# Recommendation tower: embedding gather, pairwise field dots, three-layer perceptron

A Trainium2 kernel in raw Bass, and a series of changes to it. Each change is traced through the code, then its result is given.

The kernel handles 512 samples in four blocks of 128. Each block gathers 32 groups of embedding rows, and the tensor engine takes them in 16 pairs. It transposes each pair into PSUM, the scalar and vector engines split it into a rounded part and a rest in `split`, and `dots` multiplies the parts into `dots_ps`. `halve` and `spread` combine each quad of groups into `z`, and every octet of groups then passes through `octet_parts`, `octet_fold` and `relu_folded` into `h1`, followed by `second_layer` and `output`. The tensor, vector and scalar engines run a step loop with the same index k, the last block has its own ending, which takes the final quad through `whole` and `spread_whole` instead, and counting semaphores such as `rest_set`, `z_set`, `folded` and `parts_done` order everything.

## The inputs

The reference program's inputs, by name, type and shape:

~~~text
dense_ctx: float32 [512, 16]
ids: int32 [512, 32]
tbl_0: float32 [12500, 256]
tbl_1: float32 [1250, 256]
tbl_2: float32 [1000, 256]
tbl_3: float32 [12500, 256]
tbl_4: float32 [1250, 256]
tbl_5: float32 [1000, 256]
tbl_6: float32 [12500, 256]
tbl_7: float32 [1250, 256]
tbl_8: float32 [1250, 256]
tbl_9: float32 [1000, 256]
tbl_10: float32 [1250, 256]
tbl_11: float32 [1250, 256]
tbl_12: float32 [1250, 256]
tbl_13: float32 [1000, 256]
tbl_14: float32 [1000, 256]
tbl_15: float32 [1250, 256]
tbl_16: float32 [1250, 256]
tbl_17: float32 [12500, 256]
tbl_18: float32 [12500, 256]
tbl_19: float32 [12500, 256]
tbl_20: float32 [1000, 256]
tbl_21: float32 [1000, 256]
tbl_22: float32 [1000, 256]
tbl_23: float32 [1250, 256]
tbl_24: float32 [1000, 256]
tbl_25: float32 [1250, 256]
tbl_26: float32 [1000, 256]
tbl_27: float32 [1250, 256]
tbl_28: float32 [1250, 256]
tbl_29: float32 [1000, 256]
tbl_30: float32 [1250, 256]
tbl_31: float32 [1000, 256]
W_top1: float32 [512, 512]
b_top1: float32 [512]
W_top2: float32 [512, 256]
b_top2: float32 [256]
W_top3: float32 [256, 1]
~~~

## The kernel

This version passes the check below.

~~~python
import concourse.bass as bass
from concourse import mybir
from contextlib import ExitStack
FIELDS = 32
DIM = 256
BATCH = 512
CONTEXT = 16
HIDDEN1 = 512
HIDDEN2 = 256
P = 128
LANES = P // FIELDS
HALVES = DIM // P
BLOCK = P
GROUPS = BLOCK // LANES
BLOCKS = BATCH // BLOCK
PAIR = 2
PAIRS = GROUPS // PAIR
QUAD = 4
QUADS = GROUPS // QUAD
PER_QUAD = QUAD // PAIR
OCTET = 8
OCTETS = GROUPS // OCTET
PER_OCTET = OCTET // PAIR
COLS = FIELDS // (P // FIELDS)
N1 = HIDDEN1 // P
N2 = HIDDEN2 // P
SPLIT_BUFS = 4
REFILL = GROUPS // 2
PART = LANES * OCTET
PARTS = P // PART
NARROW = HIDDEN1 // 2
FIRST_PARTS = PER_OCTET + 2
W1_LOADS = 4
def dlrm_tower(nc, ids, tables, context_t, w1, w1c, b1, w2, b2, w3, out):
    fp32 = mybir.dt.float32
    int32 = mybir.dt.int32
    ALU = mybir.AluOpType
    ACT = mybir.ActivationFunctionType
    ctx = ExitStack()
    with ctx:
        def sb(name, shape, dt=fp32):
            return ctx.enter_context(nc.sbuf_tensor(name, shape, dt))
        def ps(name, shape):
            return ctx.enter_context(nc.psum_tensor(name, shape, fp32))
        def sem(name):
            return ctx.enter_context(nc.semaphore(name))
        ids_sb = sb("ids_sb", [P, 1 + BLOCKS * GROUPS], int32)
        rows_now = [sb(f"rows_now{half}", [P, REFILL], int32) for half in range(2)]
        ident = sb("ident", [P, P])
        emb = sb("emb", [P, GROUPS, DIM])
        split = sb("split", [P, SPLIT_BUFS, PAIR, HALVES, 2, P], mybir.dt.float32r)
        whole = sb("whole", [P, QUAD, HALVES, P])
        halved = sb("halved", [P, 2, QUAD, FIELDS])
        z = sb("z", [P, COLS, BLOCK])
        w1_sb = sb("w1_sb", [P, COLS, HIDDEN1])
        w1c_sb = sb("w1c_sb", [CONTEXT, HIDDEN1])
        w2_sb = sb("w2_sb", [P, N1, HIDDEN2])
        w3_sb = sb("w3_sb", [P, N2])
        b1_sb = sb("b1_sb", [P, N1])
        b2_sb = sb("b2_sb", [P, N2])
        context_sb = sb("context_sb", [CONTEXT, BATCH])
        context_now = sb("context_now", [CONTEXT, BLOCK])
        fold = sb("fold", [P, PART])
        parts = [sb(f"parts{i}", [P, 2, NARROW]) for i in range(2)]
        h1 = sb("h1", [P, N1, BLOCK])
        h2 = sb("h2", [P, N2, BLOCK])
        y = sb("y", [1, BATCH])
        turned_ps = [ps("turned_ps0", [P, PAIR, HALVES, P]), ps("turned_ps1", [P, PAIR, HALVES, P])]
        dots_ps = [ps(f"dots_ps{i}", [P, QUAD, 2, P]) for i in range(2)]
        tail_ps = [ps(f"tail_ps{i}", [P, 512]) for i in range(2)]
        parts_ps = [tail_ps[i][:, 0:NARROW] for i in range(2)]
        folded_ps = [tail_ps[n // 2][:, NARROW + (n % 2) * PART:NARROW + (n % 2 + 1) * PART] for n in range(N1)]
        late_folded_ps = [dots_ps[0][:, n, 0, 0:PART] for n in range(N1)]
        h2_ps = [tail_ps[m][:, 0:BLOCK] for m in range(N2)]
        y_ps = tail_ps[1][0:1, BLOCK:2 * BLOCK]
        ids_in = sem("ids_in")
        refilled = [sem("refilled0"), sem("refilled1")]
        ident_zero = sem("ident_zero")
        ident_set = sem("ident_set")
        gathered = [sem(f"gathered{s}") for s in range(GROUPS)]
        w1_in = sem("w1_in")
        w1c_in = sem("w1c_in")
        w2_in = sem("w2_in")
        w3_in = sem("w3_in")
        b1_in = sem("b1_in")
        b2_in = sem("b2_in")
        context_in = sem("context_in")
        context_set = sem("context_set")
        transposed = sem("transposed")
        rounded = sem("rounded")
        rest_set = sem("rest_set")
        dotted = sem("dotted")
        halved_set = sem("halved_set")
        z_set = sem("z_set")
        z_act = sem("z_act")
        whole_set = sem("whole_set")
        h2_done = sem("h2_done")
        h2_dve = sem("h2_dve")
        h2_act = sem("h2_act")
        y_done = sem("y_done")
        fold_set = sem("fold_set")
        parts_done = sem("parts_done")
        parts_set = [sem(f"parts_set{i}") for i in range(2)]
        folded = [sem(f"folded{i}") for i in range(2)]
        folded_dve = sem("folded_dve")
        folded_act = sem("folded_act")
        y_copied = sem("y_copied")
        stored = sem("stored")
        block = ctx.enter_context(nc.Block())
        @block.sync
        def _(sp):
            sp.dma_start(ids_sb[:, :], ids).then_inc(ids_in, 16)
            sp.dma_start(b1_sb[:, :], b1).then_inc(b1_in, 16)
            sp.dma_start(b2_sb[:, :], b2).then_inc(b2_in, 16)
            sp.dma_start(w3_sb[:, :], w3).then_inc(w3_in, 16)
            sp.dma_start(context_sb[:, :], context_t).then_inc(context_in, 16)
            sp.dma_start(w1c_sb[:, :], w1c).then_inc(w1c_in, 16)
            for i in range(W1_LOADS):
                sp.wait_ge(gathered[PAIR * (i + 1)], 16)
                planes = slice(i * COLS // W1_LOADS, (i + 1) * COLS // W1_LOADS)
                sp.dma_start(w1_sb[:, planes, :], w1[:, planes, :]).then_inc(w1_in, 16)
            sp.wait_ge(gathered[PAIR * (W1_LOADS + 1)], 16)
            sp.dma_start(w2_sb[:, :, :], w2.rearrange("(k p) m -> p k m", p=P)).then_inc(w2_in, 16)
            sp.wait_ge(y_copied, BLOCKS)
            sp.dma_start(out, y[:, :]).then_inc(stored, 16)
            sp.wait_ge(stored, 16)
        @block.gpsimd
        def _(pool):
            def gather(s):
                pool.indirect_dma_start(
                    emb[:, s, :], None, tables,
                    bass.IndirectOffsetOnAxis(ap=rows_now[s // REFILL][:, s % REFILL:s % REFILL + 1], axis=0),
                ).then_inc(gathered[s], 16)
            pool.memset(ident[:, :], 0.0).then_inc(ident_zero, 1)
            pool.wait_ge(ident_zero, 1)
            pool.affine_select(out=ident[:, :], in_=ident[:, :], compare_op=ALU.not_equal, fill=1.0,
                               base=0, pattern=[[-1, P]], channel_multiplier=1).then_inc(ident_set, 1)
            for s in range(GROUPS):
                if s % REFILL == 0:
                    pool.wait_ge(refilled[s // REFILL], 1)
                gather(s)
            with pool.Fori(1, BLOCKS) as t:
                for s in range(GROUPS):
                    if s % REFILL == 0:
                        pool.wait_ge(refilled[s // REFILL], t + 1)
                    if s % PAIR == 0:
                        pool.wait_ge(transposed, PAIRS * t + (s // PAIR + 1 - PAIRS))
                    if s % PAIR == 0:
                        pool.nop(nofuse=True)
                    gather(s)
        LAYER2 = FIRST_PARTS - 1
        OUTPUT = LAYER2 + PER_OCTET
        def octet_due(k, offset):
            q, rest = divmod(k - FIRST_PARTS - offset, PER_OCTET)
            return (None, None) if rest else (q % OCTETS, 1 if q < 0 else 0)
        def due(k, offset, first, last):
            q, back = octet_due(k, offset)
            if q is None or k == PAIRS or (first and back) or (last and not back and q >= 2):
                return []
            return [(q, back)]
        def samples(t):
            return slice(t * BLOCK, (t + 1) * BLOCK) if isinstance(t, int) else bass.ds(t * BLOCK, BLOCK)
        def spread_whole(halve, lanes):
            octet, place = divmod((QUADS - 1) * QUAD, OCTET)
            for lane in lanes:
                at_z = octet * PART + lane * OCTET + place
                for c in range(P // FIELDS):
                    at = lane * FIELDS + c * COLS
                    dst = z[c * FIELDS:(c + 1) * FIELDS, :, at_z:at_z + QUAD]
                    done = halve(dst.rearrange("p j g -> p g j"),
                                 dots_ps[(QUADS - 1) % 2][lane * FIELDS:(lane + 1) * FIELDS, :, 0, at:at + COLS])
            return done
        @block.tensor
        def _(pe):
            def transposes(k, t, first=False):
                for g in range(PAIR):
                    pe.wait_ge(gathered[PAIR * k + g], 16 * t + 16)
                    if g == 0 and not (first and k < 2):
                        pe.wait_ge(rest_set, PAIRS * t + (k - 1))
                    for h in range(HALVES):
                        done = nc.tensor.transpose(turned_ps[k % 2][:, g, h, :],
                                                   emb[:, PAIR * k + g, h * P:(h + 1) * P], ident[:, :])
                done.then_inc(transposed, 1)
            def dots(k, t, first_block=False):
                q, first = divmod(PAIR * k, QUAD)
                pe.wait_ge(rest_set, PAIRS * t + (k + 1))
                if first == 0 and not (first_block and q < 2):
                    pe.wait_ge(z_set, QUADS * t + (q - 1))
                for g in range(PAIR):
                    for h in range(HALVES):
                        parts_of_x = split[:, k % SPLIT_BUFS, g, h, :, :]
                        done = nc.tensor.matmul(dots_ps[q % 2][:, first + g, :, :], parts_of_x[:, 0, :],
                                                parts_of_x, start=(h == 0), stop=(h == HALVES - 1))
                done.then_inc(dotted, 1)
            def whole_dots(groups):
                for g in groups:
                    for h in range(HALVES):
                        x = whole[:, g, h, :]
                        done = nc.tensor.matmul(dots_ps[(QUADS - 1) % 2][:, g, 0, :], x, x,
                                                start=(h == 0), stop=(h == HALVES - 1))
                return done
            def octet_parts(q, i, t, first=False, elsewhere=False):
                if i == 0:
                    pe.wait_ge(z_set, QUADS * t + (QUADS // OCTETS) * (q + 1))
                if q == 0 and i == 0:
                    pe.wait_ge(context_set, t + 1)
                if not (first and q == 0):
                    pe.wait_ge(parts_set[i], OCTETS * t + q)
                    if not elsewhere:
                        pe.wait_ge((folded_dve, folded_act)[i], OCTETS * t + q)
                if q == 0 and not first:
                    pe.wait_ge((h2_dve, h2_act)[i], t)
                if q == 1 and i == 1 and not first:
                    pe.wait_ge(y_copied, t)
                for jj in range(COLS // PARTS):
                    for c in range(PARTS):
                        j = c * (COLS // PARTS) + jj
                        done = nc.tensor.matmul(parts_ps[i][c * PART:(c + 1) * PART, :],
                                                z[:, j, q * PART:(q + 1) * PART],
                                                w1_sb[:, j, i * NARROW:(i + 1) * NARROW],
                                                start=(jj == 0), stop=(jj == COLS // PARTS - 1))
                    for c in range(PARTS if jj == 0 else 0):
                        units = NARROW // PARTS
                        nc.tensor.matmul(parts_ps[i][c * PART:(c + 1) * PART, c * units:(c + 1) * units],
                                         context_now[:, q * PART:(q + 1) * PART],
                                         w1c_sb[:, i * NARROW + c * units:i * NARROW + (c + 1) * units],
                                         start=False, stop=False, skip_group_check=True)
                done.then_inc(parts_done, 1)
            def octet_fold(q, i, t, to=folded_ps):
                pe.wait_ge(parts_set[i], OCTETS * t + (q + 1))
                for n in range(i * N1 // 2, (i + 1) * N1 // 2):
                    done = nc.tensor.matmul(to[n], parts[i][:, q % 2, n % 2 * P:(n % 2 + 1) * P], fold[:, :],
                                            start=True, stop=True)
                done.then_inc(folded[i], 1)
            def second_layer(of):
                pe.wait_ge(folded_dve, OCTETS * of + OCTETS)
                for m in range(N2):
                    for n in range(N1):
                        if m == 0 and n == N1 // 2:
                            pe.wait_ge(folded_act, OCTETS * of + OCTETS)
                        done = nc.tensor.matmul(h2_ps[m], w2_sb[:, n, m * P:(m + 1) * P], h1[:, n, :],
                                                start=(n == 0), stop=(n == N1 - 1))
                    done.then_inc(h2_done, 1)
            def output(of):
                pe.wait_ge(h2_dve, of + 1)
                pe.wait_ge(h2_act, of + 1)
                for m in range(N2):
                    done = nc.tensor.matmul(y_ps, w3_sb[:, m:m + 1], h2[:, m, :],
                                            start=(m == 0), stop=(m == N2 - 1))
                done.then_inc(y_done, 1)
            def block_of(t, steps=PAIRS, first=False, last=False):
                for k in range(steps):
                    transposes(k, t, first)
                    if k:
                        dots(k - 1, t, first)
                    elif not first:
                        dots(PAIRS - 1, t - 1)
                    if first and k == FIRST_PARTS:
                        pe.wait_ge(fold_set, 1)
                        pe.wait_ge(w1_in, 16 * W1_LOADS)
                        pe.wait_ge(w1c_in, 16)
                    for q, back in due(k, 0, first, last):
                        octet_parts(q, 0, t - back, first)
                    for q, back in due(k, 1, first, last):
                        octet_parts(q, 1, t - back, first)
                        octet_fold(q, 0, t - back)
                    for q, back in due(k, 2, first, last):
                        octet_fold(q, 1, t - back)
                    if k == LAYER2 and not first:
                        second_layer(t - 1)
                    if k == OUTPUT and not first:
                        pe.wait_ge(folded_act, OCTETS * t + 1)
                        output(t - 1)
            def whole_transposes(g, bank):
                for h in range(HALVES):
                    done = nc.tensor.transpose(turned_ps[bank][:, g % PAIR, h, :],
                                               emb[:, GROUPS - QUAD + g, h * P:(h + 1) * P], ident[:, :])
                done.then_inc(transposed, 1)
            pe.wait_ge(ident_set, 1)
            block_of(0, first=True)
            pe.wait_ge(w2_in, 16)
            pe.wait_ge(w3_in, 16)
            with pe.Fori(1, BLOCKS - 1) as t:
                block_of(t)
            t = BLOCKS - 1
            block_of(t, PAIRS - 3, last=True)
            transposes(PAIRS - 3, t)
            dots(PAIRS - 4, t)
            octet_parts(2, 0, t)
            transposes(PAIRS - 2, t)
            dots(PAIRS - 3, t)
            pe.wait_ge(gathered[GROUPS - 2], 16 * BLOCKS)
            pe.wait_ge(rest_set, PAIRS * t + (PAIRS - 2))
            whole_transposes(2, 1)
            pe.wait_ge(whole_set, 1)
            pe.wait_ge(z_set, QUADS * BLOCKS - 2)
            whole_dots((0, 1)).then_inc(dotted, 1)
            pe.wait_ge(gathered[GROUPS - 1], 16 * BLOCKS)
            whole_transposes(3, 0)
            pe.wait_ge(whole_set, 2)
            whole_dots((2,))
            pe.wait_ge(whole_set, 3)
            whole_dots((3,)).then_inc(dotted, 1)
            octet_parts(2, 1, t)
            pe.wait_ge(z_set, QUADS * BLOCKS - 1)
            octet_fold(2, 0, t, late_folded_ps)
            pe.wait_ge(z_act, 1)
            octet_parts(3, 0, t, elsewhere=True)
            octet_parts(3, 1, t, elsewhere=True)
            octet_fold(2, 1, t, late_folded_ps)
            octet_fold(3, 0, t)
            octet_fold(3, 1, t)
            second_layer(t)
            output(t)
        @block.vector
        def _(dve):
            def columns(at):
                return slice(at, at + REFILL) if isinstance(at, int) else bass.ds(at, REFILL)
            def refill(half, at):
                nc.vector.tensor_scalar(rows_now[half][:, :], ids_sb[:, at], ids_sb[:, 0:1], None,
                                        ALU.add).then_inc(refilled[half], 1)
            def spread(q, t, lanes, first=False):
                octet, place = divmod(q * QUAD, OCTET)
                if 0 in lanes:
                    dve.wait_ge(halved_set, QUADS * t + (q + 1))
                    if place == 0 and not first:
                        dve.wait_ge(parts_done, 2 * OCTETS * t + (2 * (octet + 1) - 2 * OCTETS))
                for lane in lanes:
                    at_z = octet * PART + lane * OCTET + place
                    for c in range(P // FIELDS):
                        at = lane * FIELDS + c * COLS
                        of_lane = slice(lane * FIELDS, (lane + 1) * FIELDS)
                        dst = z[c * FIELDS:(c + 1) * FIELDS, :, at_z:at_z + QUAD]
                        done = nc.vector.tensor_tensor(dst.rearrange("p j g -> p g j"),
                                                       dots_ps[q % 2][of_lane, :, 1, at:at + COLS],
                                                       halved[of_lane, q % 2, :, c * COLS:(c + 1) * COLS], ALU.add)
                if LANES - 1 in lanes:
                    done.then_inc(z_set, 1)
            def relu(dst, src, bias):
                return nc.vector.tensor_scalar(dst, src, bias, 0.0, ALU.add, ALU.max)
            def copy_parts(q, t):
                dve.wait_ge(parts_done, 2 * OCTETS * t + (2 * q + 1))
                nc.vector.tensor_copy(parts[0][:, q % 2, :], parts_ps[0]).then_inc(parts_set[0], 1)
            def relu_folded(q, t, first=False, src=folded_ps):
                dve.wait_ge(folded[0], OCTETS * t + (q + 1))
                if q == 0 and not first:
                    dve.wait_ge(h2_done, N2 * t)
                for n in range(N1 // 2):
                    done = relu(h1[:, n, q * PART:(q + 1) * PART], src[n], b1_sb[:, n:n + 1])
                done.then_inc(folded_dve, 1)
            def relu_second(t):
                dve.wait_ge(h2_done, N2 * t + 1)
                relu(h2[:, 0, :], h2_ps[0], b2_sb[:, 0:1]).then_inc(h2_dve, 1)
            def copy_y(t):
                dve.wait_ge(y_done, t + 1)
                nc.vector.tensor_copy(y[:, samples(t)], y_ps).then_inc(y_copied, 1)
            def set_context(t, first):
                if first:
                    dve.wait_ge(context_in, 16)
                else:
                    dve.wait_ge(parts_done, 2 * OCTETS * t)
                nc.vector.tensor_copy(context_now[:, :], context_sb[:, samples(t)]).then_inc(context_set, 1)
            def layers_step(k, t, first, last):
                for q, back in due(k, 1, first, last):
                    copy_parts(q, t - back)
                for q, back in due(k, 2, first, last):
                    relu_folded(q, t - back, first)
                if k == LAYER2 + 1 and not first:
                    relu_second(t - 1)
                if k == OUTPUT + 1 and not first:
                    copy_y(t - 1)
            def block_of(t, steps=PAIRS, first=False, last=False):
                for k in range(steps):
                    if k == PAIRS // 2 + 1 and not last:
                        refill(0, columns(t * GROUPS + (1 + GROUPS)))
                    layers_step(k, t, first, last)
                    if k == LAYER2:
                        set_context(t, first)
                    dve.wait_ge(rounded, PAIRS * t + (k + 1))
                    parts_of_x = split[:, k % SPLIT_BUFS, :, :, :, :]
                    nc.vector.tensor_tensor(parts_of_x[:, :, :, 1, :], turned_ps[k % 2][:, :, :, :],
                                            parts_of_x[:, :, :, 0, :].bitcast(fp32),
                                            ALU.subtract).then_inc(rest_set, 1)
                    if k == PAIRS - 1 and not last:
                        refill(1, columns(t * GROUPS + (1 + GROUPS + REFILL)))
                    q, second = divmod(k - PER_QUAD, PER_QUAD)
                    lanes = range(second * LANES // 2, (second + 1) * LANES // 2)
                    if last and k == steps - 2:
                        lanes = range(LANES)
                    if q >= 0:
                        if not (last and k == steps - 1):
                            spread(q, t, lanes, first)
                    elif not first:
                        spread(QUADS - 1, t - 1, lanes, first)
            dve.wait_ge(ids_in, 16)
            refill(0, columns(1))
            refill(1, columns(1 + REFILL))
            dve.wait_ge(ident_set, 1)
            nc.vector.tensor_reduce(fold[:, :], ident[:, :].rearrange("p (c s) -> p s c", c=PARTS),
                                    mybir.AxisListType.X, ALU.add).then_inc(fold_set, 1)
            dve.wait_ge(b1_in, 16)
            dve.wait_ge(b2_in, 16)
            block_of(0, first=True)
            with dve.Fori(1, BLOCKS - 1) as t:
                block_of(t)
            t = BLOCKS - 1
            block_of(t, PAIRS - 2, last=True)
            copy_parts(2, t)
            spread(QUADS - 2, t, range(LANES))
            dve.wait_ge(dotted, PAIRS * BLOCKS)
            spread_whole(lambda dst, src: nc.vector.tensor_scalar(dst, src, 0.5, None, ALU.mult),
                         range(LANES // 2)).then_inc(z_set, 1)
            relu_folded(2, t, src=late_folded_ps)
            copy_parts(3, t)
            relu_folded(3, t)
            relu_second(t)
            copy_y(t)
        @block.scalar
        def _(act):
            def relu(dst, src, bias):
                return nc.scalar.activation(dst, src, ACT.Relu, bias=bias)
            def copy_parts(q, t):
                act.wait_ge(parts_done, 2 * OCTETS * t + (2 * q + 2))
                nc.scalar.copy(parts[1][:, q % 2, :], parts_ps[1]).then_inc(parts_set[1], 1)
            def relu_folded(q, t, first=False, src=folded_ps):
                act.wait_ge(folded[1], OCTETS * t + (q + 1))
                if q == 0 and not first:
                    act.wait_ge(h2_done, N2 * t)
                for n in range(N1 // 2, N1):
                    done = relu(h1[:, n, q * PART:(q + 1) * PART], src[n], b1_sb[:, n:n + 1])
                done.then_inc(folded_act, 1)
            def relu_second(t):
                act.wait_ge(h2_done, N2 * t + 2)
                relu(h2[:, 1, :], h2_ps[1], b2_sb[:, 1:2]).then_inc(h2_act, 1)
            def layers_step(k, t, first, last):
                for q, back in due(k, 2, first, last):
                    copy_parts(q, t - back)
                for q, back in due(k, 3, first, last):
                    relu_folded(q, t - back, first)
                if k == LAYER2 + 1 and not first:
                    relu_second(t - 1)
            def halve(q, t, first=False):
                act.wait_ge(dotted, PAIRS * t + PER_QUAD * (q + 1))
                if not (first and q < 2):
                    act.wait_ge(z_set, QUADS * t + (q - 1))
                for lane in range(LANES):
                    of_lane = slice(lane * FIELDS, (lane + 1) * FIELDS)
                    done = nc.scalar.activation(halved[of_lane, q % 2, :, :], dots_ps[q % 2][of_lane, :, 0, of_lane],
                                                ACT.Copy, scale=0.5)
                done.then_inc(halved_set, 1)
            def block_of(t, steps=PAIRS, first=False, last=False):
                for k in range(steps):
                    layers_step(k, t, first, last)
                    act.wait_ge(transposed, PAIRS * t + (k + 1))
                    if not (first and k < SPLIT_BUFS):
                        act.wait_ge(dotted, PAIRS * t + (k - SPLIT_BUFS + 1))
                    nc.scalar.copy(split[:, k % SPLIT_BUFS, :, :, 0, :], turned_ps[k % 2][:, :, :, :])\
                        .then_inc(rounded, 1)
                    if k % PER_QUAD == 0:
                        if k:
                            halve(k // PER_QUAD - 1, t, first)
                        elif not first:
                            halve(QUADS - 1, t - 1)
            def copy_whole(groups, bank, count):
                act.wait_ge(transposed, count)
                at = groups[0] % PAIR
                nc.scalar.copy(whole[:, groups[0]:groups[0] + len(groups), :, :],
                               turned_ps[bank][:, at:at + len(groups), :, :]).then_inc(whole_set, 1)
            act.wait_ge(b1_in, 16)
            act.wait_ge(b2_in, 16)
            block_of(0, first=True)
            with act.Fori(1, BLOCKS - 1) as t:
                block_of(t)
            t = BLOCKS - 1
            block_of(t, PAIRS - 2, last=True)
            copy_whole((0, 1), 0, PAIRS * BLOCKS - 1)
            halve(QUADS - 2, t)
            copy_whole((2,), 1, PAIRS * BLOCKS)
            copy_whole((3,), 0, PAIRS * BLOCKS + 1)
            act.wait_ge(dotted, PAIRS * BLOCKS)
            spread_whole(lambda dst, src: nc.scalar.activation(dst, src, ACT.Copy, scale=0.5),
                         range(LANES // 2, LANES)).then_inc(z_act, 1)
            copy_parts(2, t)
            copy_parts(3, t)
            relu_folded(2, t, src=late_folded_ps)
            relu_folded(3, t)
            relu_second(t)
def _pair_rows():
    import numpy as np
    at = -np.ones((P, COLS), np.int64)
    i, j = np.triu_indices(FIELDS, k=1)
    at[(j // COLS) * FIELDS + i, j % COLS] = np.arange(len(i))
    at[(i // COLS) * FIELDS + j, i % COLS] = np.arange(len(i))
    return at
def kernel(**inputs):
    import numpy as np
    import concourse.bacc as bacc
    from concourse.bass_utils import run_bass_kernel_spmd
    tables = [np.asarray(inputs[f"tbl_{f}"]) for f in range(FIELDS)]
    first_row = np.concatenate([[0], np.cumsum([t.shape[0] for t in tables])[:-1]]).astype(np.int32)
    ids = np.asarray(inputs["ids"]).reshape(BLOCKS, OCTETS, LANES, OCTET, FIELDS)
    w1 = np.asarray(inputs["W_top1"])
    at = _pair_rows()
    w1_planes = np.zeros((P, COLS, HIDDEN1), w1.dtype)
    w1_planes[at >= 0] = w1[at[at >= 0]]
    arrays = {
        "ids": np.concatenate([np.tile(first_row, LANES).reshape(P, 1),
                               ids.transpose(2, 4, 0, 1, 3).reshape(P, BLOCKS * GROUPS)], axis=1),
        "tables": np.concatenate(tables, axis=0),
        "context_t": np.ascontiguousarray(np.asarray(inputs["dense_ctx"]).T),
        "w1": w1_planes,
        "w1c": np.ascontiguousarray(w1[-CONTEXT:]),
        "b1": np.ascontiguousarray(np.asarray(inputs["b_top1"]).reshape(N1, P).T),
        "w2": np.asarray(inputs["W_top2"]),
        "b2": np.ascontiguousarray(np.asarray(inputs["b_top2"]).reshape(N2, P).T),
        "w3": np.ascontiguousarray(np.asarray(inputs["W_top3"]).reshape(N2, P).T),
    }
    nc = bacc.Bacc("TRN2", target_bir_lowering=False, num_devices=1)
    args = [nc.dram_tensor(name, a.shape, mybir.dt.from_np(a.dtype), kind="ExternalInput").ap()
            for name, a in arrays.items()]
    out = nc.dram_tensor("y_out", (1, BATCH), mybir.dt.float32, kind="ExternalOutput").ap()
    dlrm_tower(nc, *args, out)
    r = run_bass_kernel_spmd(nc, [arrays], core_ids=[0])
    return r.results[0]["y_out"].reshape(BATCH, 1)
~~~

## The check

Each version is built for the chip and then run in the instruction-level simulator with its race detector on. The run must end, and the outputs must be finite and agree with the reference within bounds. A version can fail by a data race (a PSUM bank conflict among them), a semaphore race, a deadlock, NaN or inf, wrong values, a read of memory that it has not written, or a refusal by the build. The simulator fills memory that was never written with NaN and refuses most reads of bytes that still belong to an earlier tile.

## Change 1, to the kernel above

~~~diff
--- before.py
+++ after.py
@@ -29,7 +29,8 @@
 PART = LANES * OCTET
 PARTS = P // PART
 NARROW = HIDDEN1 // 2
-FIRST_PARTS = PER_OCTET + 2
+LAG = 2
+FIRST_PARTS = PER_OCTET + LAG + 1
 W1_LOADS = 4
 def dlrm_tower(nc, ids, tables, context_t, w1, w1c, b1, w2, b2, w3, out):
     fp32 = mybir.dt.float32
@@ -150,6 +151,16 @@
                     gather(s)
         LAYER2 = FIRST_PARTS - 1
         OUTPUT = LAYER2 + PER_OCTET
+        CATCH_UP = PAIRS - 5
+        def dots_due(k, last):
+            if last and k >= CATCH_UP:
+                return [k - LAG, k - 1] if k == CATCH_UP else [k - 1]
+            return [k - LAG]
+        def spread_due(k, last):
+            q, second = divmod(k - PER_QUAD - LAG + 1, PER_QUAD)
+            if last and k >= CATCH_UP:
+                return (k - CATCH_UP + 4, range(LANES)) if k - CATCH_UP < 2 else (None, None)
+            return q, range(second * LANES // 2, (second + 1) * LANES // 2)
         def octet_due(k, offset):
             q, rest = divmod(k - FIRST_PARTS - offset, PER_OCTET)
             return (None, None) if rest else (q % OCTETS, 1 if q < 0 else 0)
@@ -251,10 +262,11 @@
             def block_of(t, steps=PAIRS, first=False, last=False):
                 for k in range(steps):
                     transposes(k, t, first)
-                    if k:
-                        dots(k - 1, t, first)
+                    before_layers, *after_layers = dots_due(k, last)
+                    if before_layers >= 0:
+                        dots(before_layers, t, first)
                     elif not first:
-                        dots(PAIRS - 1, t - 1)
+                        dots(before_layers + PAIRS, t - 1)
                     if first and k == FIRST_PARTS:
                         pe.wait_ge(fold_set, 1)
                         pe.wait_ge(w1_in, 16 * W1_LOADS)
@@ -271,6 +283,8 @@
                     if k == OUTPUT and not first:
                         pe.wait_ge(folded_act, OCTETS * t + 1)
                         output(t - 1)
+                    for pair in after_layers:
+                        dots(pair, t)
             def whole_transposes(g, bank):
                 for h in range(HALVES):
                     done = nc.tensor.transpose(turned_ps[bank][:, g % PAIR, h, :],
@@ -286,6 +300,7 @@
             block_of(t, PAIRS - 3, last=True)
             transposes(PAIRS - 3, t)
             dots(PAIRS - 4, t)
+            octet_fold(1, 1, t)
             octet_parts(2, 0, t)
             transposes(PAIRS - 2, t)
             dots(PAIRS - 3, t)
@@ -383,15 +398,11 @@
                                             ALU.subtract).then_inc(rest_set, 1)
                     if k == PAIRS - 1 and not last:
                         refill(1, columns(t * GROUPS + (1 + GROUPS + REFILL)))
-                    q, second = divmod(k - PER_QUAD, PER_QUAD)
-                    lanes = range(second * LANES // 2, (second + 1) * LANES // 2)
-                    if last and k == steps - 2:
-                        lanes = range(LANES)
-                    if q >= 0:
-                        if not (last and k == steps - 1):
-                            spread(q, t, lanes, first)
-                    elif not first:
-                        spread(QUADS - 1, t - 1, lanes, first)
+                    q, lanes = spread_due(k, last)
+                    if q is not None and q >= 0:
+                        spread(q, t, lanes, first)
+                    elif q is not None and not first:
+                        spread(q + QUADS, t - 1, lanes)
             dve.wait_ge(ids_in, 16)
             refill(0, columns(1))
             refill(1, columns(1 + REFILL))
@@ -473,6 +484,7 @@
                 block_of(t)
             t = BLOCKS - 1
             block_of(t, PAIRS - 2, last=True)
+            relu_folded(1, t)
             copy_whole((0, 1), 0, PAIRS * BLOCKS - 1)
             halve(QUADS - 2, t)
             copy_whole((2,), 1, PAIRS * BLOCKS)
~~~

The change issues `dots` two steps behind `transposes`, moves `spread` and the layers one step later, and adds a catch-up to the last block. Two things are to be checked: whether the last block issues every `dots` pair, `spread` quad and octet 1 fold and relu exactly once, and whether `halve`, left at its old step, can have its `dotted` wait met without a cycle.

In the last block, tensor steps 0 and 1 take pairs 14 and 15 of the block before, steps 2 to 10 pairs 0 to 8, step 11 pairs 9 and 10, step 12 pair 11. The named calls add 12 and 13, and `whole_dots` the final quad. `spread_due` gives quads 0 to 3 in steps 3 to 10, quad 4 in 11, quad 5 in 12, none in 13; quad 6 is named. `FIRST_PARTS` is 7, so octet 1's second fold falls in step 13 and its scalar relu in step 14, past loops of 13 and 14 steps. The added calls supply each once.

`halve` of quad q stays in scalar step k = 2q + 2 and awaits `dotted` 16t + k, pair k - 1, issued in tensor step k + 1 ahead of that step's layers. It needs `rest_set` 16t + k from vector step k - 1, fed by an earlier scalar copy. Tensor layers through step k need no scalar work past the head of step k, ahead of `halve`. Quad 5 finds pair 11 in tensor step 12. The chain has no circle.

Verdict: it passes the check.

Result: the version passed the check.

## Change 2, on top of change 1

~~~diff
--- before.py
+++ after.py
@@ -398,11 +398,15 @@
                                             ALU.subtract).then_inc(rest_set, 1)
                     if k == PAIRS - 1 and not last:
                         refill(1, columns(t * GROUPS + (1 + GROUPS + REFILL)))
-                    q, lanes = spread_due(k, last)
-                    if q is not None and q >= 0:
-                        spread(q, t, lanes, first)
-                    elif q is not None and not first:
-                        spread(q + QUADS, t - 1, lanes)
+                    q, second = divmod(k - PER_QUAD, PER_QUAD)
+                    lanes = range(second * LANES // 2, (second + 1) * LANES // 2)
+                    if last and k == steps - 2:
+                        lanes = range(LANES)
+                    if q >= 0:
+                        if not (last and k == steps - 1):
+                            spread(q, t, lanes, first)
+                    elif not first:
+                        spread(QUADS - 1, t - 1, lanes, first)
             dve.wait_ge(ids_in, 16)
             refill(0, columns(1))
             refill(1, columns(1 + REFILL))
@@ -467,11 +471,12 @@
                         act.wait_ge(dotted, PAIRS * t + (k - SPLIT_BUFS + 1))
                     nc.scalar.copy(split[:, k % SPLIT_BUFS, :, :, 0, :], turned_ps[k % 2][:, :, :, :])\
                         .then_inc(rounded, 1)
-                    if k % PER_QUAD == 0:
-                        if k:
-                            halve(k // PER_QUAD - 1, t, first)
+                    q, lanes = spread_due(k, last)
+                    if q is not None and 0 in lanes:
+                        if q >= 0:
+                            halve(q, t, first)
                         elif not first:
-                            halve(QUADS - 1, t - 1)
+                            halve(q + QUADS, t - 1)
             def copy_whole(groups, bank, count):
                 act.wait_ge(transposed, count)
                 at = groups[0] % PAIR
~~~

The change returns `spread` on the vector engine to its earlier steps and places `halve` on the scalar engine by `spread_due`. Two things are to be checked: whether `spread` can wait on `halved_set` for a `halve` placed at a later step without a cycle through `rest_set`, `transposed` and `dotted`, and whether both last-block schedules cover the same quads once each and in order.

Put k = 2q + 2. `spread` of quad q begins in vector step k and awaits `halved_set` 8t + q + 1, while `halve(q, t, first)` stands in scalar step k + 1. The vector engine has by then raised `rest_set` to 16t + k + 1. Scalar step k + 1 needs `transposed` 16t + k + 2 and, for `halve`, `dotted` 16t + k, pair k - 1. Tensor step k + 1 issues both ahead of its layers, and both ask for `rest_set` 16t + k, raised in vector step k - 1. Tensor layers through step k need vector work no further than what precedes `spread` in step k, such as `copy_parts`. The `z_set` that `halve` awaits is quad q - 2, from vector step k - 3. No circle closes.

In the last block `spread` takes quads 0 to 3 in steps 2 to 9, quad 4 in 10 and 11, quad 5 whole in 12, and quad 6 by name. `halve` takes 0 to 3 in steps 3, 5, 7 and 9, quad 4 in 11, quad 5 in 12, and quad 6 by name. Pairs 9 and 11 arrive in tensor steps 11 and 12.

Verdict: it passes the check.

Result: the version passed the check.

## Change 3, to the kernel above

~~~diff
--- before.py
+++ after.py
@@ -242,9 +242,8 @@
                                                 start=(n == 0), stop=(n == N1 - 1))
                     done.then_inc(h2_done, 1)
             def output(of):
-                pe.wait_ge(h2_dve, of + 1)
-                pe.wait_ge(h2_act, of + 1)
                 for m in range(N2):
+                    pe.wait_ge((h2_dve, h2_act)[m], of + 1)
                     done = nc.tensor.matmul(y_ps, w3_sb[:, m:m + 1], h2[:, m, :],
                                             start=(m == 0), stop=(m == N2 - 1))
                 done.then_inc(y_done, 1)
~~~

The change splits the two waits at the head of `output`, so that each matmul gets the wait for the engine that writes its own half of `h2`. Two things are to be checked: whether each `h2[:, m, :]` is complete when its matmul reads it, and whether the first write to `y_ps` always follows the scalar engine's read of `h2_ps[1]` in the same `tail_ps[1]` bank.

The vector `relu_second` writes `h2[:, 0, :]` and raises `h2_dve`; the scalar one writes `h2[:, 1, :]` and raises `h2_act`, each once per block. `pe.wait_ge((h2_dve, h2_act)[m], of + 1)` stands ahead of the matmul that reads `h2[:, m, :]`, so each operand is complete when read.

`y_ps` is row 0, columns 128 to 255, of `tail_ps[1]`, and `h2_ps[1]` is columns 0 to 127 of the same 2048-byte bank. Within a block, `pe.wait_ge(folded_act, OCTETS * t + 1)` precedes `output(t - 1)`, and the scalar engine raises that count in step 9, behind `relu_second` in step 6. The final `output(t)` follows `second_layer(t)` directly. There `h2_done` 7 releases the vector relu while the m = 1 matmuls run, and `h2_done` 8 releases the scalar one. With `h2_dve` at 4, the first `y_ps` matmul can start while the scalar engine reads `h2_ps[1]`. Both touch quadrant 0, which the Trainium skill, in "PSUM — Partial Sum Buffer", names a bank collision that corrupts reads.

Verdict: it fails with a data race.

Result: the version failed with a data race.

~~~text
PsumBankConflict: PSUM bank conflict (core 0): Activation READ(tail_ps1) and the earlier PE WRITE(tail_ps1) both use PSUM bank 7, partitions 0-31, and nothing orders them: the earlier instruction is PE instruction #999 and engine Activation is only synchronized with PE instructions through #998. Two engines may not access one 2048-byte PSUM bank within the same 32-partition quadrant at the same time, reads included and whether or not their bytes overlap (here partitions 0-0 on PE and 0-127 on Activation): the bank is one single-ported RAM per partition and the hardware does not arbitrate. On trn2 the NEFF runs to completion and NRT reports TRAINIUM_NC_ERROR_TYPE_PSUM_COLLISION (NRT_EXEC_COMPLETED_WITH_ERR, code 1004), a colliding read can return corrupted data and a colliding Activation or DVE write is mostly dropped; measured for every pairing of a PE write, an Activation read or write and a DVE read or write in one block, clean across quadrants and across banks. Order the two with a semaphore wait, or put them on different banks. (neuron-cc's scheduler fences such pairs, in a pass concourse does not run; Tile serializes the accesses to each PSUM bank.)
[cut]
~~~

## Change 4, to the kernel above

~~~diff
--- before.py
+++ after.py
@@ -473,6 +473,7 @@
                 block_of(t)
             t = BLOCKS - 1
             block_of(t, PAIRS - 2, last=True)
+            relu_folded(1, t)
             copy_whole((0, 1), 0, PAIRS * BLOCKS - 1)
             halve(QUADS - 2, t)
             copy_whole((2,), 1, PAIRS * BLOCKS)
~~~

The change adds a call of `relu_folded(1, t)` on the scalar engine in the last block, after `block_of` and before `copy_whole`. Two things are to be checked: whether the counts of `folded_act` that `octet_parts` and `second_layer` await still stand for the octets they name, and whether the call's reads of `folded_ps` are ordered against the tensor engine's next writes to `tail_ps[1]`.

In the last block t is 3, and scalar step 13 already runs `relu_folded(1, t)`, since `due(k, 3, first, last)` gives q = 1; `folded_act` is then 14. The added call makes it 15 and `relu_folded(2, t, src=late_folded_ps)` makes it 16. `octet_parts(2, 1, t)` awaits 14 and is served, but `second_layer` awaits 16 and can read octet 3's columns of `h1` early, a fault near the end.

The tensor engine's next write to `tail_ps[1]` is `octet_parts(2, 1, t)`, behind `pe.wait_ge(whole_set, 3)`, and those copies follow the call in the scalar engine's strict FIFO. The reads are ordered.

The call also rewrites `h1[:, 2, 32:64]` and `h1[:, 3, 32:64]` from step 13. Its wait, `folded[1]` 14, descends from `parts_set[1]` 14, raised in scalar step 12; `transposed` 62 and `dotted` 58 between the calls reach no later. No wait covers the first writes, so the two writes of `h1` race, well before `second_layer`. Equal values would leave a chip's bytes unharmed here; the short count would not.

Verdict: it fails with a data race.

Result: the version failed with a data race.

~~~text
RaceCondition: Single-core race (core 0)
WRITE(h1) without proper synchronization with prior op WRITE(h1) which is Activation instruction #225, but this WRITE is only synchronized with Activation instructions through #219.
Prior Instruction I-2624 : ACT Activation wait:S[folded1]>=14 out=[dt.float32@h1_set+288:[[512, 128], [1, 32]]] in=[dt.float32@tail_ps1_set+256:[[512, 128], [1, 32]], dt.float32@b1_sb_set+2:[[4, 128], [1, 1]], 1, 0] func=ActivationFunctionType.Relu 
Current Instruction I-2630 : ACT Activation wait:S[folded1]>=14 out=[dt.float32@h1_set+288:[[512, 128], [1, 32]]] in=[dt.float32@tail_ps1_set+256:[[512, 128], [1, 32]], dt.float32@b1_sb_set+2:[[4, 128], [1, 1]], 1, 0] func=ActivationFunctionType.Relu 
~~~
